# A change to a kernel

A Trainium2 kernel in Tile for eight cores. Each change is traced through the code before it is run; then its result is given, and at the end why.

## The inputs

From the reference program:

~~~python
kernel_name = 'mk_macaron_d1_jaxref_r4_a2a419'
~~~

The reference program's inputs, by name, type and shape, before any split over the cores:

~~~text
L0_attn_x: bfloat16 [4, 2048, 256]
L0_attn_Wq: bfloat16 [256, 256]
L0_attn_bq: bfloat16 [256]
L0_attn_Wk: bfloat16 [256, 256]
L0_attn_bk: bfloat16 [256]
L0_attn_Wv: bfloat16 [256, 256]
L0_attn_bv: bfloat16 [256]
L0_attn_Wo: bfloat16 [256, 256]
L0_attn_bo: bfloat16 [256]
L0_ffn_router_w: bfloat16 [256, 8]
L0_ffn_w1: bfloat16 [256, 1024]
L0_ffn_b1: bfloat16 [1024]
L0_ffn_w2: bfloat16 [1024, 256]
L0_ffn_b2: bfloat16 [256]
~~~

## The kernel

This version passes the check below. Parts that the changes do not touch are left out, as marked.

~~~python
import numpy as np
import ml_dtypes
import concourse.bass as bass
import concourse.tile as tile
from concourse import mybir
from concourse.libnrt import PhysicalAddress, logical_to_physical_core_id
from concourse.kernels.custom_comms.operand import get_peer_info
ACT = mybir.ActivationFunctionType
ALU = mybir.AluOpType
AX = mybir.AxisListType
F32 = mybir.dt.float32
BF = mybir.dt.bfloat16
ET = mybir.EngineType
P = 128
D = 256
NH = 16
NT = 8
CT = 4
CW = CT * P
NF = 8
BLOCKS = ((0, 2), (2, 2), (4, 1), (5, 1), (6, 1), (7, 1))
SCALE = 0.25
EPS = 1e-5
GC0 = 0.7978845608028654
GC1 = 0.044715
HOLD = 1.001
PE_COLS = 1550
ACT_COLS = 400
SHIFT = 20.0
TINY = 1e-36
SUM_MIN = 1e-30
SUM_MAX = 1e33
def input_shard_spec():
    return {"L0_attn_x": (("core_a", "core_b"), "hbm", None)}
def _constants():
    half = 8
    inv = 1.0 / 10000.0 ** (np.arange(half, dtype=np.float32) / half)
    ang = np.outer(np.arange(2048, dtype=np.float32), inv)
    ang = np.concatenate([ang, ang], axis=-1)
    cs = np.concatenate([np.cos(ang), np.sin(ang)], axis=-1).astype(np.float32)
    table = np.zeros((8, 4, 32, 1024), np.float32)
    for r in range(8):
        own = cs[(r % 2) * 1024 : (r % 2 + 1) * 1024]
        own = own.reshape(P, NT, 32).transpose(2, 1, 0).reshape(32, 1024)
        table[r] = own
    ident = np.eye(P, dtype=np.float32).astype(ml_dtypes.bfloat16)
    fold = np.zeros((P, P), np.float32)
    for p in range(P):
        for m in range(P):
            if p // 32 == m // 32 and p % 16 == m % 16:
                fold[p, m] = 1.0
    fold = fold.astype(ml_dtypes.bfloat16)
# ... lines 53 to 63 left out
    spread = spread.reshape(P, 3 * P).astype(ml_dtypes.bfloat16)
    return table.reshape(1024, 1024), np.concatenate([ident, fold, sel.astype(ml_dtypes.bfloat16)], axis=1), spread
def _route(arm, dst_rank):
    rank = arm.logical % 8
    base = arm.logical - rank
    phys = logical_to_physical_core_id(base + dst_rank, arm.pa.node_id)
    info = get_peer_info(arm.pa, PhysicalAddress.from_phys(phys, node_id=arm.pa.node_id))
    return info.peer_pid, info.peer_routing_id, info.peer_dma_mask
def kernel(tc, ins, outs):
    nc = tc.nc
# ... lines 74 to 77 left out
    pid = nc.sync.partition_id()
    x_in = ins["L0_attn_x"][0].rearrange("(p n) d -> p n d", n=NT)
    out_view = outs[0].rearrange("b (h p n) d -> (b h) p n d", h=2, n=NT)
    import contextlib
    with contextlib.ExitStack() as es:
# ... lines 83 to 87 left out
        def ctile(shape, dt, name):
            return cp.tile(shape, dt, name=name, tag=name)
        def pmisc(shape, dt, name):
            return ps_m.tile(shape, dt, name=name, tag="misc")
        def pacc(shape, dt, name):
            return ps_a.tile(shape, dt, name=name, tag="acc")
        def pbig(shape, dt, name):
            return ps_s[-1].tile(shape, dt, name=name, tag="s")
# ... lines 96 to 98 left out
        mats = ctile([P, 2 * P + 68], BF, "mats")
        ident, fold, sel = mats[:, 0:P], mats[:, P : 2 * P], mats[:, 2 * P :]
        w1 = ctile([P, 2, 1024], BF, "w1")
        w2 = ctile([P, NF, D], BF, "w2")
# ... lines 103 to 107 left out
        def wview(k):
            return ins[k].rearrange("(c p) f -> p c f", p=P)
        nc.sync.dma_start(out=xp[0][:, 0:2, :], in_=x_in[:, 0:2, :])
        nc.scalar.dma_start(out=xp[0][:, 2:4, :], in_=x_in[:, 2:4, :])
# ... lines 112 to 114 left out
        nc.scalar.dma_start(out=w1[:], in_=wview("L0_ffn_w1"))
        nc.sync.dma_start(out=b1r[:], in_=ins["L0_ffn_b1"][:].rearrange("(t p) -> t p", p=P))
        nc.sync.dma_start(out=rw[:], in_=wview("L0_ffn_router_w"))
        nc.sync.dma_start(out=wraw["Wv"][:], in_=wview("L0_attn_Wv"))
        nc.sync.dma_start(out=wraw["Wo"][:], in_=wview("L0_attn_Wo"))
        nc.sync.dma_start(out=xp[1][:], in_=x_in[:, CT:, :])
        nc.sync.dma_start(out=w2[:], in_=wview("L0_ffn_w2"))
        nc.sync.dma_start(out=rope[:], in_=d_table[bass.ds(pid * P, P), :])
        spread = ctile([P, 3, P], BF, "spread")
        nc.sync.dma_start(out=spread[:], in_=d_spread[:, :].rearrange("p (k m) -> p k m", k=3))
        for i, k in enumerate(["L0_ffn_b2", "L0_attn_bq", "L0_attn_bk", "L0_attn_bv", "L0_attn_bo"]):
            nc.gpsimd.dma_start(out=rows[0:1, i, :], in_=ins[k][:].unsqueeze(0))
        warm = ctile([P, CW], BF, "warm")
        nc.vector.memset(warm[:], 0.0)
        ones = ctile([1, CW], BF, "ones")
        nc.vector.memset(ones[:], 1.0)
        nhalf = ctile([P, CT], F32, "nhalf")
        nc.gpsimd.memset(nhalf[:], -0.5)
        va = [ctile([P, CT, NH, 32], BF, f"va{c}") for c in range(4)]
        kT = [ctile([P, 4, CW], BF, f"kT{c}") for c in range(4)]
        qT = [ctile([P, 4, CW], BF, f"qT{c}") for c in range(2)]
        b1 = ctile([P, NF], F32, "b1")
        wT = {}
        bqk = {k: ctile([P, 4], F32, f"P{k}") for k in ("bq", "bk")}
        bvb = ctile([P, D], F32, "bvb")
        x1 = [ctile([P, CT, D], F32, f"x1_{c}") for c in range(2)]
        x2 = ctile([P, NT, D], F32, "x2")
        part = [ctile([P, CW], F32, f"part{g}") for g in range(4)]
        early = ctile([P, 16 * (NT - 1) + 3 * P], F32, "early")
        recs = early[:, : 16 * (NT - 1)].rearrange("p (g t j) -> p g t j", g=4, j=4)
        rect = ctile([P, P + 2], F32, "rect")
        woP = ctile([P, 4, D], BF, "woP")
        lim = ctile([P, 4], F32, "lim")
        onec = ctile([P, 1], F32, "onec")
        nc.gpsimd.memset(onec[:], 1.0)
        okc = ctile([1, 1], F32, "okc")
        oks = ctile([1, 8, 1], F32, "oks")
        bad = ctile([1, 1], mybir.dt.int32, "bad")
        euler = ctile([P, 1, 8], F32, "euler")
        nc.gpsimd.memset(euler[:], float(np.e))
        def ln_pair_stats(src, a, b, mv, st, tag, stats=True):
            r = wp.tile([P, 2], F32, name=f"rs{tag}{a}", tag="rs", bufs=6)
            for t in range(a, b) if stats else ():
                nc.vector.bn_stats(st[:, t, :], src[:, t, :])
            for t in range(a, b):
                nc.vector.bn_aggr(mv[:, t, :], st[:, t, :])
            (nc.vector if b - a == 1 else nc.gpsimd).tensor_scalar(r[:, : b - a], mv[:, a:b, 1], EPS, None, op0=ALU.add)
            nc.gpsimd.tensor_tensor(r[:, : b - a], r[:, : b - a], nhalf[:, : b - a], op=ALU.pow)
            return r
        def ln_pair_norm(src, dst, a, b, mv, r):
            for t in range(a, b):
                nc.vector.tensor_scalar(dst[:, t, :], src[:, t, :], mv[:, t, 0:1], r[:, t - a : t - a + 1],
                                  op0=ALU.subtract, op1=ALU.mult)
        def early_sums():
            nc.vector.tensor_reduce(rect[:, P : P + 1], early[:], axis=AX.X, op=ALU.min)
            nc.vector.tensor_reduce(rect[:, P + 1 : P + 2], early[:], axis=AX.X, op=ALU.max)
        def safe_sums():
            nc.vector.tensor_reduce(lim[:, 0:1], rect[:], axis=AX.X, op=ALU.min)
            nc.vector.tensor_reduce(lim[:, 1:2], rect[:], axis=AX.X, op=ALU.max)
            nc.vector.tensor_scalar(lim[:, 2:3], lim[:, 0:1], 1.0 / SUM_MAX, None, op0=ALU.is_ge)
            nc.vector.scalar_tensor_tensor(lim[:, 3:4], lim[:, 1:2], 1.0 / SUM_MIN, lim[:, 2:3],
                                           op0=ALU.is_le, op1=ALU.mult)
        def ln_gen(src, dst, n, tag, before=None, between=None):
            st = wp.tile([P, CT, 6], F32, name=f"st{tag}", tag="st")
            mv = wp.tile([P, CT, 2], F32, name=f"mv{tag}", tag="mv")
            rs = []
            for a in range(0, n, 2):
                b = min(a + 2, n)
                if before is not None:
                    for t in range(a, b):
                        before(t)
                rs.append(ln_pair_stats(src, a, b, mv, st, tag))
                yield 99
            if between is not None:
                between()
            for i, a in enumerate(range(0, n, 2)):
                ln_pair_norm(src, dst, a, min(a + 2, n), mv, rs[i])
                yield 99
        def layernorm(*args, **kw):
            run(ln_gen(*args, **kw))
        work = [0]
        def mm(out, lhsT, rhs, **kw):
            work[0] += rhs.free_size() * rhs.partition_size() // P
            nc.tensor.matmul(out, lhsT=lhsT, rhs=rhs, **kw)
        def tr(out, src, idn):
            work[0] += P
            nc.tensor.transpose(out, src, idn)
        def transpose_gen(src, n, tag, out, pool=None, copy=None):
            w = n * P
            dst = wp.tile([P, 2, w], BF, name=f"tT{tag}", tag=f"tT{n}")
            ps = (pool or pmisc)([P, 2, w], BF, f"tp{tag}")
            for t in range(n):
                if t == 2:
                    yield HOLD
                for c in range(2):
                    tr(ps[:, c, t * P : (t + 1) * P], src[:, t, c * P : (c + 1) * P], ident)
            (copy or nc.vector.tensor_copy)(dst[:], ps[:])
            out.append(dst)
            yield 99
        def transposed(*args, **kw):
            out = []
            run(transpose_gen(*args, out, **kw))
            return out[0]
        def router_mm(xnT, n, tag, lp):
            for t in range(n):
                for c in range(2):
                    mm(lp[:, t, :], lhsT=xnT[:, c, t * P : (t + 1) * P], rhs=rw[:, c, :],
                       start=(c == 0), stop=(c == 1))
            top = wp.tile([P, CT, 8], F32, name=f"rt{tag}", tag="rt")
            d = wp.tile([P, CT, 2], F32, name=f"rd{tag}", tag="rd")
            for t in range(n):
                nc.vector.max(top[:, t, :], lp[:, t, :])
            nc.vector.tensor_tensor(d[:, :n], top[:, :n, 0:2], top[:, :n, 0:1].to_broadcast([P, n, 2]), op=ALU.subtract)
            nc.gpsimd.tensor_tensor(d[:, :n], euler[:, :, 0:2].to_broadcast([P, n, 2]), d[:, :n], op=ALU.pow)
            return d
        def router_w(d, n, tag):
            z = wp.tile([P, CT, 1], F32, name=f"rz{tag}", tag="rz")
            w = wp.tile([P, CT, 1], F32, name=f"rw{tag}", tag="rwt", bufs=4)
            nc.vector.tensor_tensor(z[:, :n], d[:, :n, 0:1], d[:, :n, 1:2], op=ALU.add)
            nc.vector.reciprocal(z[:, :n], z[:, :n])
            nc.vector.scalar_tensor_tensor(d[:, :n], d[:, :n], 0.5, z[:, :n].to_broadcast([P, n, 2]),
                                           op0=ALU.mult, op1=ALU.mult)
            nc.vector.tensor_tensor(w[:, :n], d[:, :n, 0:1], d[:, :n, 1:2], op=ALU.add)
            return w
        def router_last(xnT, lp):
            top = wp.tile([P, 8], F32, name="toplast", tag="toplast", bufs=1)
            d = wp.tile([P, 4], F32, name="dlast", tag="dlast", bufs=1)
            for c in range(2):
                mm(lp[:, 0, :], lhsT=xnT[:, c, :], rhs=rw[:, c, :], start=(c == 0), stop=(c == 1))
            nc.vector.max(top[:], lp[:, 0, :])
            nc.vector.tensor_scalar(d[:, 0:2], top[:, 0:2], top[:, 0:1], None, op0=ALU.subtract)
            nc.gpsimd.tensor_tensor(d[:, 0:2], euler[:, 0, 0:2], d[:, 0:2], op=ALU.pow)
            return d
        def router_last_w(d):
            nc.vector.tensor_scalar(d[:, 2:3], d[:, 0:1], d[:, 1:2], 2.0, op0=ALU.add, op1=ALU.mult)
            nc.vector.reciprocal(d[:, 2:3], d[:, 2:3])
            nc.vector.tensor_scalar(d[:, 3:4], d[:, 1:2], d[:, 2:3], None, op0=ALU.mult)
            w = wp.tile([P, CT, 1], F32, name="wlast", tag="rwt", bufs=4)
            nc.vector.scalar_tensor_tensor(w[:, 0, :], d[:, 0:1], d[:, 2:3], d[:, 3:4], op0=ALU.mult, op1=ALU.add)
            return w
        def ffn2_mm(ps, hT, t):
            mm(ps, lhsT=ones[:, :P], rhs=rows[0:1, 0, :], start=True, stop=False)
            for f in range(NF):
                mm(ps, lhsT=hT[:, f, t * P : (t + 1) * P], rhs=w2[:, f, :], start=False, stop=(f == NF - 1))
                if f % 2 == 1 and f < NF - 1:
                    yield HOLD
        def run(gen):
            for _ in gen:
                pass
        def hidden_direct(xnT, tag, after):
            hT = wp.tile([P, NF, CW], BF, name=f"hT{tag}", tag="hT4", bufs=2)
            for f in range(NF):
                ps = pbig([P, CW], F32, f"hp{tag}{f}")
                for c in range(2):
                    nc.tensor.matmul(ps[:], lhsT=w1[:, c, f * P : (f + 1) * P], rhs=xnT[:, c, :],
                                     start=(c == 0), stop=(c == 1))
                nc.scalar.activation(hT[:, f, :], ps[:], ACT.Gelu_apprx_tanh, bias=b1[:, f : f + 1])
                after(f)
            return hT
        def hidden_last(xnT, tag):
            hT = wp.tile([P, NF, P], BF, name=f"hT{tag}", tag="hT1", bufs=1)
            for a in range(2):
                ps = hidden_bias[a]
                for f in range(4):
                    for c in range(2):
                        mm(ps[:, f, :], lhsT=w1[:, c, (4 * a + f) * P : (4 * a + f + 1) * P], rhs=xnT[:, c, :],
                           start=False, stop=(c == 1 and f == 3))
                nc.scalar.activation(hT[:, 4 * a : 4 * a + 4, :], ps[:], ACT.Gelu_apprx_tanh)
            return hT
# ... lines 284 to 286 left out
        def prep_hidden_bias():
            for a in range(2):
                ps = pbig([P, 4, P], F32, f"hplast{a}")
                mm(ps[:], lhsT=b1r[:], rhs=blk[:, 4 * a : 4 * a + 4, :], start=True, stop=False)
                hidden_bias.append(ps)
        def hidden_tanh(xnT, n, tag, out):
            w = n * P
            hT = wp.tile([P, NF, w], BF, name=f"hT{tag}", tag=f"hT{n}", bufs=2 if n == 4 else 1)
# ... lines 295 to 297 left out
            if npair == 1:
# ... lines 299 to 310 left out
                v = wp.tile([P, s, w], BF, name=f"gv{tag}", tag="gv")
# ... lines 312 to 316 left out
                th = wp.tile([P, s, w], BF, name=f"gt{tag}", tag="gt")
# ... lines 318 to 326 left out
            def span(p):
                return hT[:, p * s : (p + 1) * s, :]
            def square(p, a):
                if a == 0:
                    vs[p] = wp.tile([P, s, w], BF, name=f"gv{tag}{p}", tag="gv")
                h = hT[:, p * s + a * k : p * s + (a + 1) * k, :]
                nc.gpsimd.tensor_tensor(vs[p][:, a * k : (a + 1) * k, :], h, h, op=ALU.mult)
            def cubic(p):
                nc.vector.tensor_scalar(vs[p][:], vs[p][:], GC1, 1.0, op0=ALU.mult, op1=ALU.add)
                nc.vector.tensor_tensor(vs[p][:], vs[p][:], span(p), op=ALU.mult)
            def tanh(p):
                ths[p] = wp.tile([P, s, w], BF, name=f"gt{tag}{p}", tag="gt")
                nc.scalar.activation(ths[p][:], vs[p][:], ACT.Tanh, scale=GC0)
                work[0] -= ACT_COLS
            def finish(p):
                nc.vector.tensor_scalar(ths[p][:], ths[p][:], 1.0, 0.5, op0=ALU.add, op1=ALU.mult)
                nc.vector.tensor_tensor(span(p), ths[p][:], span(p), op=ALU.mult)
# ... lines 344 to 375 left out
        def prep_weight(ps, k):
            for i in range(2):
                for o in range(2):
                    tr(ps[:, i, o * P : (o + 1) * P], wraw[k][:, o, i * P : (i + 1) * P], ident)
        def prep_qk(k):
            ps = pbig([P, 2, D], BF, f"wps{k}")
            prep_weight(ps, k)
            t = ctile([P, 2, NH, 32], BF, f"T{k}")
            v = ps[:].rearrange("p c (h d) -> p c h d", d=16)
            nc.scalar.copy(t[:, :, :, 0:16], v)
            nc.scalar.activation(t[:, :, :, 16:24], v[:, :, :, 8:16], ACT.Copy, scale=-1.0)
            nc.scalar.copy(t[:, :, :, 24:32], v[:, :, :, 0:8])
            wT[k] = t
        def prep_vo():
            ps = pbig([P, 2, 2, D], BF, "wpsvo")
            t = ctile([P, 2, 2, D], BF, "Tvo")
            for i, k in enumerate(("Wv", "Wo")):
                prep_weight(ps[:, i], k)
                wT[k] = t[:, i]
            nc.vector.tensor_copy(t[:], ps[:])
        def prep_bias_rows():
            for i, k in ((1, "bq"), (2, "bk")):
                t = ctile([1, NH, 32], BF, f"T{k}")
                v = rows[0:1, i, :].rearrange("p (h d) -> p h d", d=16)
                nc.gpsimd.tensor_copy(t[:, :, 0:16], v)
                nc.gpsimd.tensor_scalar(t[:, :, 16:24], v[:, :, 8:16], -1.0, None, op0=ALU.mult)
                nc.gpsimd.tensor_copy(t[:, :, 24:32], v[:, :, 0:8])
                wT[k] = t
        def prep_bias():
            ps = pacc([P, 8 + D], F32, "bps")
            for i, k in ((0, "bq"), (1, "bk")):
                for g in range(4):
                    mm(ps[:, 4 * i + g : 4 * i + g + 1], lhsT=wT[k][0:1, 4 * g : 4 * g + 4, :],
                                     rhs=ones[0:1, 0:1], start=True, stop=True)
            mm(ps[:, 8:], lhsT=ones[0:1, :P], rhs=rows[0:1, 3, :], start=True, stop=True)
            def evacuate():
                nc.vector.tensor_copy(bqk["bq"][:], ps[:, 0:4])
                nc.vector.tensor_copy(bqk["bk"][:], ps[:, 4:8])
                nc.vector.tensor_copy(bvb[:], ps[:, 8:])
            return evacuate
        def proj_mm(w, g, xnT, ps):
            for i in range(2):
                mm(ps[:], lhsT=wT[w][:, i, 4 * g : 4 * g + 4, :], rhs=xnT[:, i, :],
                                 start=(i == 0), stop=(i == 1))
                if i == 0:
                    yield HOLD
        def k_group(c, g, xnT, pool):
            ps = pool([P, CW], F32, f"pk{c}{g}")
            yield from proj_mm("Wk", g, xnT, ps)
            nc.vector.scalar_tensor_tensor(kT[c][:, g, :], ps[:], bqk["bk"][:, g : g + 1],
                                           rope[:, c * CW : (c + 1) * CW], op0=ALU.add, op1=ALU.mult)
            yield 199
        def q_group_a(c, g, xnT, pool, out):
            ps = pool([P, CW], F32, f"pq{c}{g}")
            yield from proj_mm("Wq", g, xnT, ps)
            r = wp.tile([P, CW], BF, name=f"rp{c}{g}", tag="rp")
            nc.vector.scalar_tensor_tensor(r[:], ps[:], bqk["bq"][:, g : g + 1],
                                           rope[:, c * CW : (c + 1) * CW], op0=ALU.add, op1=ALU.mult)
            out.append(r)
        def q_group_b(c, g, r, pool, copy):
            ps = pool([P, CW], F32, f"pf{c}{g}")
            mm(ps[:], lhsT=fold, rhs=r[:], start=True, stop=True)
            copy(qT[c][:, g, :], ps[:])
        def q_group(c, g, xnT, pool):
            out = []
            yield from q_group_a(c, g, xnT, pool, out)
            yield 199
            q_group_b(c, g, out[0], pool, nc.vector.tensor_copy)
            yield 199
        def v_proj(c, xnT, pools):
            for t0, pool in ((0, pools[0]), (2, pools[1])):
                ps = pool([P, 2, D], F32, f"pv{c}{t0}")
                for b in range(2):
# ... lines 449 to 451 left out
                    for i in range(2):
                        mm(ps[:, b, :], lhsT=xnT[:, i, t * P : (t + 1) * P], rhs=wT["Wv"][:, i, :],
                                         start=(i == 0), stop=(i == 1))
                for b in range(2):
                    nc.vector.tensor_tensor(va[c][:, t0 + b, :, 0:16], ps[:, b, :].rearrange("p (h d) -> p h d", d=16),
                                            bvb[:].rearrange("p (h d) -> p h d", d=16), op=ALU.add)
                yield 199
        def exchange(c):
            with tc.collective(replica_groups=[list(range(8))], shared_outs=[kT[2 + c][:], va[2 + c][:]], sems=1,
                               alternate_barrier_sems=True) as cc:
                (recv,) = cc.sems
                for arm in tc.SwitchCoreId([ET.Pool], n=128):
                    peer_pid, rid, mask = _route(arm, (arm.logical % 8) ^ 1)
                    cc.remote_dma(kT[2 + c][:], kT[c][:], remote_sem=recv, pid=peer_pid, routing_id=rid, dma_engine_mask=mask)
                    cc.remote_dma(va[2 + c][:], va[c][:], remote_sem=recv, pid=peer_pid, routing_id=rid, dma_engine_mask=mask)
                    n = 2 * bin(mask).count("1")
                    cc.wait_inc(recv, n, acquire=[kT[2 + c][:], va[2 + c][:]])
        def share_flag():
            with tc.collective(replica_groups=[list(range(8))], shared_outs=[oks[:]], sems=1) as cc:
                (recv,) = cc.sems
                cc.remote_dma_broadcast_einops(oks[:], okc[:], remote_sem=recv, repeat="R p f -> S p R f")
                cc.wait_inc(recv, 16, acquire=[oks[:]])
        def gather(y, rbuf, t0, n, last=False, redo=False):
            q = nc.gpsimd if redo else nc.sync
            (nc.scalar if last else q).dma_start(out=out_view[0][:, t0 : t0 + n, :], in_=y[:])
            with tc.collective(replica_groups=[list(range(8))], shared_outs=[rbuf[:]], sems=1,
                               alternate_barrier_sems=True) as cc:
                (recv,) = cc.sems
                for arm in tc.SwitchCoreId([ET.Pool, ET.SP], n=128):
                    rank = arm.logical % 8
                    if rank == 0:
# ... lines 483 to 489 left out
                        q.dma_start(out=out_view[1:8, :, t0 : t0 + n, :].rearrange("r p n d -> p r n d"), in_=rbuf[:])
                    else:
                        peer_pid, rid, mask = _route(arm, 0)
                        cc.remote_dma(rbuf[:, rank - 1], y[:], remote_sem=recv, pid=peer_pid, routing_id=rid,
                                      dma_engine_mask=mask)
        def mk_tiles():
            units = []
            def seg(name, q0, n, kts, partial):
                m = 512 // n
                for g in range(4):
                    for i in range(0, len(kts), m):
                        for j in range(4):
                            units.append(dict(seg=name, q0=q0, n=n, g=g, j=j, kts=kts[i : i + m], first=i == 0,
                                              last=i + m >= len(kts), partial=partial, id=len(units)))
            seg(0, 0, 512, list(range(0, 4)), 0)
            seg(1, 0, 512, list(range(8, 12)), 1)
            for t0, n in BLOCKS:
                kts = list(range(4, 8)) + list(range(12, 16)) if t0 < CT else list(range(16))
                seg(2 + t0, t0 * P, n * P, kts, 2 if t0 < CT else None)
            return [dict(id=i // 3, units=units[i : i + 3]) for i in range(0, len(units), 3)]
        tiles = mk_tiles()
        acc_now = [None]
        def emit_qk(b, extra=0):
            s = pbig([P, 3, CW], F32, f"s{b['id']}")
            for x in range(extra):
                nc.tensor.matmul(s[:, x % 3, :], lhsT=warm[:, :P], rhs=warm[:], start=True, stop=True)
            for m in range(4):
                for x, u in enumerate(b["units"]):
                    if m >= len(u["kts"]):
                        continue
                    n, g, j = u["n"], u["g"], u["j"]
                    kc, kk = divmod(u["kts"][m], CT)
                    nc.tensor.matmul(s[:, x, m * n : (m + 1) * n],
                                     lhsT=kT[kc][32 * j : 32 * j + 32, g, kk * P : (kk + 1) * P],
                                     rhs=qT[u["q0"] // CW][32 * j : 32 * j + 32, g, u["q0"] % CW : u["q0"] % CW + n],
                                     start=True, stop=True, tile_position=(32 * j, 0))
            b["s"] = s
        def emit_exp(b):
            k = len(b["units"])
            pt = ptp.tile([P, 3, CW], BF, name=f"p{b['id']}", tag="pt")
            nc.scalar.activation(pt[:, :k, :], b["s"][:, :k, :], ACT.Exp, scale=SCALE, bias=-SHIFT)
            for x, u in enumerate(b["units"]):
                u["p"] = pt[:, x, :]
        def emit_pv(units):
            if units[0]["first"] and units[0]["j"] == 0:
                acc_now[0] = ps_a.tile([P, CW], F32, name=f"acc{units[0]['id']}", tag="acc")
            acc = acc_now[0]
            for m in range(4):
                for u in units:
                    if m >= len(u["kts"]):
                        continue
                    n, g, j = u["n"], u["g"], u["j"]
                    kc, kk = divmod(u["kts"][m], CT)
                    nc.tensor.matmul(acc[32 * j : 32 * j + 32, :n], lhsT=va[kc][:, kk, 4 * g + j, :],
                                     rhs=u["p"][:, m * n : (m + 1) * n],
                                     start=(u["first"] and m == 0), stop=(u["last"] and m == len(u["kts"]) - 1),
                                     tile_position=(0, 32 * j))
            u = units[-1]
            if not (u["last"] and u["j"] == 3):
                return None
            n, g = u["n"], u["g"]
            with tc.high_priority():
                if u["partial"] == 0:
                    nc.vector.tensor_copy(part[g][:], acc[:])
                    return None
                if u["partial"] == 1:
                    nc.vector.tensor_tensor(part[g][:], acc[:], part[g][:], op=ALU.add)
                    return None
                fin = wp.tile([P, 2 * P], BF, name=f"fin{u['id']}", tag="fin", bufs=4)
                if u["partial"] == 2:
                    nc.vector.scalar_tensor_tensor(fin[:, :n], acc[:, :n], TINY, part[g][:, u["q0"] : u["q0"] + n],
                                                   op0=ALU.add, op1=ALU.add)
                else:
                    nc.vector.tensor_scalar(fin[:, :n], acc[:, :n], TINY, None, op0=ALU.add)
                return fin
        ctx_of = {}
        done_g = {}
        def norm_gen(fin, t0, n, g, name):
            if g == 0:
                ctx_of[t0] = wp.tile([P, n, D], BF, name=f"ctx{name}", tag=f"ctxq{t0}", bufs=1)
            ctx = ctx_of[t0]
            yield 99
            ps = pmisc([P, n, 68], F32, f"nz{name}{g}")
            for t in range(n):
                mm(ps[:, t, :], lhsT=fin[:, t * P : (t + 1) * P], rhs=sel, start=True, stop=True)
            rec = recs[:, g, t0 : t0 + n, :]
            nc.vector.reciprocal(rec, ps[:, :, 64:68])
            nc.vector.tensor_tensor(
                ctx[:, :, g * 64 : (g + 1) * 64].rearrange("p t (j d) -> p t j d", d=16),
                ps[:, :, 0:64].rearrange("p t (j d) -> p t j d", d=16),
                rec.unsqueeze(3).to_broadcast([P, n, 4, 16]), op=ALU.mult)
            done_g[t0] = done_g.get(t0, 0) + 1
        def norm_last(fin, g):
            yield 99
            ps = pmisc([P, P], F32, f"nzl{g}")
            mm(ps[:], lhsT=spread[:, 0, :], rhs=fin[:, :P], start=True, stop=True)
            at = 16 * (NT - 1) + g * P
            if g == 0:
                ctx_of["T"] = wp.tile([P, 4, P], BF, name="ctxT", tag="anT", bufs=1)
            ctxT = ctx_of["T"]
            rec = early[:, at : at + P] if g < 3 else rect[:, :P]
            nc.vector.reciprocal(rec, ps[:])
            nc.vector.tensor_tensor(ctxT[:, g, :], fin[:, :P], rec, op=ALU.mult)
            done_g[NT - 1] = g + 1
        def project_last(ps):
            ctxT = ctx_of["T"]
            mm(ps, lhsT=ones[:, :P], rhs=rows[0:1, 4, :], start=True, stop=False)
            for g in range(3):
                mm(ps, lhsT=ctxT[:, g, :], rhs=woP[:, g, :], start=False, stop=False)
        def spread_wo():
            for i in range(2):
                ps = pmisc([P, 2, D], F32, f"wop{i}")
                for b in range(2):
                    mm(ps[:, b, :], lhsT=spread[:, 1 + b, :], rhs=wT["Wo"][:, i, :], start=True, stop=True)
                    if b == 0:
                        yield HOLD
                nc.vector.tensor_copy(woP[:, 2 * i : 2 * i + 2, :], ps[:])
                yield 99
        def warm_up(ps, n):
            for i in range(n):
                mm(ps[:], lhsT=warm[:, :P], rhs=warm[:], start=True, stop=True)
        def exact_head(t, g, j, dst):
            rows_j = slice(32 * j, 32 * j + 32)
            tag = f"e{t}{g}{j}"
            mx = wp.tile([P, 4], F32, name=f"mx{tag}", tag="mx")
            ss = []
            for x in range(2):
                s = pbig([P, 2, CW], F32, f"s{tag}{x}")
                for y in range(2):
                    mm(s[:, y, :], lhsT=qT[t // CT][rows_j, g, (t % CT) * P : (t % CT + 1) * P],
                                     rhs=kT[2 * x + y][rows_j, g, :], start=True, stop=True, tile_position=(32 * j, 0))
                nc.vector.tensor_reduce(mx[:, x : x + 1], s[:].rearrange("p a w -> p (a w)"), axis=AX.X, op=ALU.max)
                ss.append(s)
            nc.vector.tensor_tensor(mx[:, 2:3], mx[:, 0:1], mx[:, 1:2], op=ALU.max)
            nc.vector.tensor_scalar(mx[:, 3:4], mx[:, 2:3], -SCALE, None, op0=ALU.mult)
            acc = pacc([P, 32], F32, f"acc{tag}")
            for x in range(2):
                pt = ptp.tile([P, 2, CW], BF, name=f"p{tag}{x}", tag="pt")
                nc.scalar.activation(pt[:], ss[x][:], ACT.Exp, scale=SCALE, bias=mx[:, 3:4])
                tp = pmisc([P, 2, CW], BF, f"tp{tag}{x}")
                for kt in range(8):
                    c, kk = divmod(kt, CT)
                    tr(tp[:, c, kk * P : (kk + 1) * P], pt[:, c, kk * P : (kk + 1) * P], ident)
                pT = ptp.tile([P, 2, CW], BF, name=f"pT{tag}{x}", tag="pt")
                nc.vector.tensor_copy(pT[:], tp[:])
                for kt in range(8):
                    c, kk = divmod(kt, CT)
                    mm(acc[:], lhsT=pT[:, c, kk * P : (kk + 1) * P], rhs=va[2 * x + c][:, kk, 4 * g + j, :],
                                     start=(x == 0 and kt == 0), stop=(x == 1 and kt == 7))
            nc.vector.reciprocal(mx[:, 0:1], acc[:, 16:17])
            nc.vector.tensor_scalar(dst, acc[:, 0:16], mx[:, 0:1], None, op0=ALU.mult)
        def finish_gen(t0, n, last, rbuf, mark=""):
            tag = f"q{t0}{mark}"
            if last:
                ps = tail_po[0]
                mm(ps, lhsT=ctx_of["T"][:, 3, :], rhs=woP[:, 3, :], start=False, stop=True)
                nc.vector.tensor_tensor(x2[:, t0, :], ps, x1[t0 // CT][:, t0 % CT, :], op=ALU.add)
                yield 99
            else:
                out = []
                yield from transpose_gen(ctx_of[t0], n, f"c{tag}", out)
                cT = out[0]
            for a in range(0, n, 2) if not last else ():
                k = min(2, n - a)
                ps = pmisc([P, k, D], F32, f"po{tag}{a}")
                for b in range(k):
                    t = a + b
                    mm(ps[:, b, :], lhsT=ones[:, :P], rhs=rows[0:1, 4, :], start=True, stop=False)
                    for i in range(2):
                        mm(ps[:, b, :], lhsT=cT[:, i, t * P : (t + 1) * P], rhs=wT["Wo"][:, i, :],
                                         start=False, stop=(i == 1))
                    if b < k - 1:
                        yield HOLD
                T = t0 + a
                nc.vector.tensor_tensor(x2[:, T : T + k, :], ps[:], x1[T // CT][:, T % CT : T % CT + k, :], op=ALU.add)
                yield 199 if a + 2 < n else 99
            if last:
                prep_hidden_bias()
                warm_up(tail_ps[0], 6)
            src = x2[:, t0 : t0 + n, :]
            xn = wp.tile([P, n, D], BF, name=f"xn{tag}", tag=f"xn{n}", bufs=2 if n == 4 else 1)
            yield from ln_gen(src, xn, n, tag, between=safe_sums if last else None)
            if last:
                xnT = transposed(xn, n, tag)
                lp = pmisc([P, CT, 8], F32, f"lp{tag}")
                d = router_last(xnT, lp)
                hT = hidden_last(xnT, tag)
                w = router_last_w(d)
                cnt = pacc([1, 1], F32, "cnt")
                mm(cnt[:], lhsT=lim[:, 3:4], rhs=onec[:], start=True, stop=True)
                nc.scalar.copy(okc[:], cnt[:])
                share_flag()
            else:
                out = []
                yield from transpose_gen(xn, n, tag, out)
                xnT = out[0]
                lp = pmisc([P, CT, 8], F32, f"lp{tag}")
                d = router_mm(xnT, n, tag, lp)
                yield 99
                out = []
                yield from hidden_tanh(xnT, n, tag, out)
                hT = out[0]
                w = router_w(d, n, tag)
            y = wp.tile([P, n, D], BF, name=f"y{tag}", tag=f"yq{t0}", bufs=1)
            for t in range(n):
                ps = pmisc([P, D], F32, f"fp{tag}{t}")
                yield from ffn2_mm(ps[:], hT, t)
                nc.vector.scalar_tensor_tensor(y[:, t, :], ps[:], w[:, t, :], x2[:, t0 + t, :],
                                               op0=ALU.mult, op1=ALU.add)
                yield 99
            gather(y, rbuf, t0, n, last, bool(mark))
        def chunk1_gen(hT, wl):
            w = wl[0]
# ... lines 703 to 713 left out
            xn = wp.tile([P, CT, D], BF, name="anB", tag="xn4", bufs=2)
# ... lines 715 to 726 left out
        with tc.manual_schedule(engines={ET.PE, ET.Activation, ET.DVE, ET.Pool}):
# ... lines 728 to 730 left out
            ffn_ps = [ps_f.tile([P, k, D], F32, name=f"ff{i}", tag=f"ff{i}") for i, k in enumerate((2, 1, 1))]
            wps = pacc([P, CW], F32, "warmps")
            dummy = wp.tile([P, 1], F32, name="dummy", tag="dummy", bufs=1)
            nc.scalar.activation(dummy[:], warm[:, 0:1], ACT.Gelu_apprx_tanh)
            warm_up(wps, 8)
            def bias2(i):
                k = 2 if i == 0 else 1
                nc.tensor.matmul(ffn_ps[i][:], lhsT=ones[:, :P], rhs=rows[0:1, 0:1, :].to_broadcast([1, k, D]),
                                 start=True, stop=False)
            pss = [ffn_ps[max(t - 1, 0)][:, t % 2 if t < 2 else 0, :] for t in range(CT)]
            def half_transpose(src, dst, ps, h, copy):
                for t in range(2 * h, 2 * h + 2):
                    for c in range(2):
                        nc.tensor.transpose(ps[:, c, (t % 2) * P : (t % 2 + 1) * P], src[:, t, c * P : (c + 1) * P], ident)
                copy(dst[:, :, h * 2 * P : (h + 1) * 2 * P], ps[:])
            xn = wp.tile([P, CT, D], BF, name="xnA", tag="xn4", bufs=2)
            st = wp.tile([P, CT, 6], F32, name="stA", tag="st")
            mv = wp.tile([P, CT, 2], F32, name="mvA", tag="mv")
            xnT = wp.tile([P, 2, CW], BF, name="tTA", tag="tT4")
# ... lines 750 to 765 left out
            def ffn2_f(hT, f, t):
                nc.tensor.matmul(pss[t], lhsT=hT[:, f, t * P : (t + 1) * P], rhs=w2[:, f, :],
                                 start=False, stop=(f == NF - 1 and t > 0))
            keep = {}
            xnB = wp.tile([P, CT, D], BF, name="xnB", tag="xn4", bufs=2)
            def after(f):
# ... lines 772 to 777 left out
                if f == 3:
                    keep["evac"]()
                    stB = wp.tile([P, CT, 6], F32, name="stB", tag="st")
                    mvB = wp.tile([P, CT, 2], F32, name="mvB", tag="mv")
# ... lines 782 to 796 left out
            def residual(t):
                nc.vector.scalar_tensor_tensor(x1[0][:, t, :], pss[t], w[:, t, :], xp[0][:, t, :],
                                               op0=ALU.mult, op1=ALU.add)
            xn = wp.tile([P, CT, D], BF, name="anA", tag="anA", bufs=1)
            an = wp.tile([P, 2, CW], BF, name="anT", tag="anT", bufs=1)
            sta = wp.tile([P, CT, 6], F32, name="sta", tag="st")
            mva = wp.tile([P, CT, 2], F32, name="mva", tag="mv")
# ... lines 804 to 807 left out
            rl = {t: wp.tile([P, 2], F32, name=f"rsa{t}", tag="rs", bufs=6) for t in (2, 3)}
            def last_aggr(t):
                nc.vector.bn_aggr(mva[:, t, :], sta[:, t, :])
            def last_rstd(t):
                nc.vector.tensor_scalar(rl[t][:, 0:1], mva[:, t, 1:2], EPS, None, op0=ALU.add)
                nc.gpsimd.tensor_tensor(rl[t][:, 0:1], rl[t][:, 0:1], nhalf[:, 0:1], op=ALU.pow)
            residual(2)
            nc.vector.bn_stats(sta[:, 2, :], x1[0][:, 2, :])
# ... lines 816 to 826 left out
            def after_b(f):
                if f == 3:
                    half_transpose(xn, an, pmisc([P, 2, 2 * P], BF, "tpa0"), 0, nc.vector.tensor_copy)
                if f == 4:
                    half_transpose(xn, an, pacc([P, 2, 2 * P], BF, "tpa1"), 1, nc.vector.tensor_copy)
                if f == 6:
                    run(q_group_a(0, 0, an, pmisc, rq))
                if f == 7:
                    run(k_group(0, 0, an, pacc))
                    q_group_b(0, 0, rq[0], pmisc, nc.vector.tensor_copy)
            hB = hidden_direct(xnTB, "B", after_b)
            nc.scalar.activation(dummy[:], nhalf[:, 0:1], ACT.Exp)
            start_pool.close()
            ps_s.append(es.enter_context(tc.psum_pool(name="ps_s", bufs=2, reuse_waits="tile")))
            emit_qk(tiles[0])
            emit_exp(tiles[0])
            run(v_proj(0, an, (pmisc, pacc)))
            def router_b_gen():
                lp = pmisc([P, CT, 8], F32, "lpB")
                d = router_mm(xnTB, CT, "B", lp)
                yield 99
                yield 99
                yield 99
                wB.append(router_w(d, CT, "B"))
                yield 99
            wB = []
            def start_gen():
                yield from k_group(0, 1, an, pmisc)
                yield from q_group(0, 1, an, pmisc)
                yield from k_group(0, 2, an, pmisc)
                yield from q_group(0, 2, an, pmisc)
                yield from k_group(0, 3, an, pmisc)
                exchange(0)
                yield from q_group(0, 3, an, pmisc)
            queue = [start_gen(), router_b_gen(), chunk1_gen(hB, wB), spread_wo()]
            safe = [True]
            debt = [0]
            def dummies():
                debt[0] = max(debt[0] + PE_COLS - 3 * CW // 2 - work[0], -CW // 2)
                work[0] = 0
                extra = min(max(round(debt[0] / CW), 0), 3)
                debt[0] -= extra * CW
                return extra
            skip = [0]
            turn = [0]
            def pump(budget):
                if skip[0]:
                    skip[0] -= 1
                    return
                while queue and budget > 0:
                    try:
                        cost = next(queue[0])
                        safe[0] = cost != HOLD
                        if cost == 199:
                            turn[0] ^= 1
                        skip[0] = 1 if cost == 299 or (cost == 199 and turn[0] == 0) else 0
                        budget -= cost
                    except StopIteration:
                        safe[0] = True
                        queue.pop(0)
            def pump_norm():
                if norms and safe[0]:
                    started[0] = next(norms[0], None) is not None
                    if not started[0]:
                        norms.pop(0)
                        skip[0] = 0
                        return True
                return False
            seg_t = {2 + t0: (t0, n) for t0, n in BLOCKS}
            norms = []
            started = [False]
            todo = []
            def step_pv():
                g = (todo[0]["seg"], todo[0]["g"])
                units = []
                while todo and (todo[0]["seg"], todo[0]["g"]) == g and len(units) < 4:
                    units.append(todo.pop(0))
                fin = emit_pv(units)
                if fin is not None:
                    u = units[-1]
                    t0, n = seg_t[u["seg"]]
                    norms.append(norm_gen(fin, t0, n, u["g"], f"n{t0}") if t0 < NT - 1 else norm_last(fin, u["g"]))
                    if u["g"] == 3:
                        def late(t0=t0, n=n, direct=(t0 == 7)):
                            while done_g.get(t0, 0) < 4:
                                yield 99
                            yield from finish_gen(t0, n, direct, rbufs[t0])
                        queue.append(late())
            for k, b in enumerate(tiles):
                if k > 0:
                    emit_exp(b)
                if k + 1 < len(tiles):
                    emit_qk(tiles[k + 1], dummies())
                else:
                    pre = pbig([P, 2, CW], F32, "preps")
                    project_last(pre[:, 0, :D])
                    tail_po.append(pre[:, 0, :D])
                    early_sums()
                    warm_up(pre[:, 1], 2)
                if todo:
                    step_pv()
                if not pump_norm():
                    pump(2)
                todo.extend(b["units"])
            while todo:
                step_pv()
            tail_ps.append(pacc([P, CW], F32, "tailps"))
            nc.scalar.activation(dummy[:], nhalf[:, 0:1], ACT.Gelu_apprx_tanh)
            while norms:
                pump_norm()
                if not safe[0]:
                    pump(1)
            warm_up(pre[:, 1], 1)
            while queue:
                pump(1000)
            nc.vector.tensor_reduce(lim[0:1, 0:1], oks[:].rearrange("p r f -> p (r f)"), axis=AX.X, op=ALU.min)
            nc.vector.tensor_scalar(bad[:], lim[0:1, 0:1], P - 0.5, None, op0=ALU.is_lt)
        unsafe = nc.values_load(bad[:], min_val=0, max_val=1)
        with tc.If(unsafe != 0, preferred_fallthrough_block=False):
            for t in range(NT):
                t0, n = next((a, b) for a, b in BLOCKS if a <= t < a + b)
                if t == t0:
                    ctx_of[t0] = wp.tile([P, n, D], BF, name=f"ctxr{t0}", tag=f"ctxq{t0}", bufs=1)
                for h in range(NH):
                    g, j = divmod(h, 4)
                    exact_head(t, g, j, ctx_of[t0][:, t - t0, h * 16 : h * 16 + 16])
                if t == t0 + n - 1:
                    run(finish_gen(t0, n, False, rbufs[t0], "r"))
~~~

## The check

Each version is built for the chip and then run in the instruction-level simulator with its race detector on. The run must end, and the outputs must be finite and agree with the reference within bounds. A version can fail by a data race, a semaphore race, a deadlock, NaN or inf, wrong values, a read of memory that it has not written, or a refusal by the build. The simulator fills memory that was never written with NaN and refuses most reads of bytes that still belong to an earlier tile. Tile gives a tile its slot at its first write; tiles of one tag take their slots in the order in which the code first writes them, while other ready work may be reordered; a deadlock over slots is found when the kernel is built. The race detector takes semaphore waits and drains, with what follows from them, as order. Queue order serves between TensorE's matmuls and transposes, except in the row-tile case below; on another engine it does not order a compute instruction's write after an earlier compute instruction's read, whatever the distance. It also counts as data races, when nothing orders them, two engines on one PSUM bank and 32-partition quadrant, reads included; two matmuls from different row tiles of one tiling mode into one bank and quadrant; and two Pool instructions in which different Q7 cores both read or both write the same 16 partitions, the cores being counted from each operand's start partition. A wait on an engine's compute instruction covers its earlier compute instructions. Most reads of SBUF or PSUM bytes last written under another tensor's name are refused, padding included.

## Change 1, to the kernel above

~~~diff
--- before.py
+++ after.py
@@ -142,7 +142,11 @@
         part = [ctile([P, CW], F32, f"part{g}") for g in range(4)]
         early = ctile([P, 16 * (NT - 1) + 3 * P], F32, "early")
         recs = early[:, : 16 * (NT - 1)].rearrange("p (g t j) -> p g t j", g=4, j=4)
-        rect = ctile([P, P + 2], F32, "rect")
+        rect = ctile([P, 6], F32, "rect")
+        recl = ctile([P, 4], BF, "recl")
+        recb = ctile([P, P], F32, "recb")
+        tiny = ctile([1, 4], BF, "tiny")
+        nc.gpsimd.memset(tiny[:], TINY)
         woP = ctile([P, 4, D], BF, "woP")
         lim = ctile([P, 4], F32, "lim")
         onec = ctile([P, 1], F32, "onec")
@@ -166,9 +170,10 @@
                 nc.vector.tensor_scalar(dst[:, t, :], src[:, t, :], mv[:, t, 0:1], r[:, t - a : t - a + 1],
                                   op0=ALU.subtract, op1=ALU.mult)
         def early_sums():
-            nc.vector.tensor_reduce(rect[:, P : P + 1], early[:], axis=AX.X, op=ALU.min)
-            nc.vector.tensor_reduce(rect[:, P + 1 : P + 2], early[:], axis=AX.X, op=ALU.max)
+            nc.vector.tensor_reduce(rect[:, 4:5], early[:], axis=AX.X, op=ALU.min)
+            nc.vector.tensor_reduce(rect[:, 5:6], early[:], axis=AX.X, op=ALU.max)
         def safe_sums():
+            nc.vector.tensor_copy(rect[:, 0:4], recl[:])
             nc.vector.tensor_reduce(lim[:, 0:1], rect[:], axis=AX.X, op=ALU.min)
             nc.vector.tensor_reduce(lim[:, 1:2], rect[:], axis=AX.X, op=ALU.max)
             nc.vector.tensor_scalar(lim[:, 2:3], lim[:, 0:1], 1.0 / SUM_MAX, None, op0=ALU.is_ge)
@@ -548,6 +553,8 @@
             if not (u["last"] and u["j"] == 3):
                 return None
             n, g = u["n"], u["g"]
+            if u["seg"] == NT + 1 and g == 3:
+                return acc
             with tc.high_priority():
                 if u["partial"] == 0:
                     nc.vector.tensor_copy(part[g][:], acc[:])
@@ -587,10 +594,34 @@
             if g == 0:
                 ctx_of["T"] = wp.tile([P, 4, P], BF, name="ctxT", tag="anT", bufs=1)
             ctxT = ctx_of["T"]
-            rec = early[:, at : at + P] if g < 3 else rect[:, :P]
+            rec = early[:, at : at + P]
             nc.vector.reciprocal(rec, ps[:])
             nc.vector.tensor_tensor(ctxT[:, g, :], fin[:, :P], rec, op=ALU.mult)
             done_g[NT - 1] = g + 1
+        last_sums = []
+        pending = []
+        def sum_last(units):
+            pending.extend(units)
+            if done_g.get(NT - 1, 0) < 3:
+                return
+            if not last_sums:
+                last_sums.append(pmisc([P, 4], F32, "sums"))
+                mm(last_sums[0][:], lhsT=ones[:, :P], rhs=tiny[:], start=True, stop=False)
+            while pending:
+                u = pending.pop(0)
+                for m in range(4):
+                    end = u["last"] and u["j"] == 3 and m == 3
+                    mm(last_sums[0][:, u["j"] : u["j"] + 1], lhsT=u["p"][:, m * P : (m + 1) * P],
+                       rhs=va[0][:, 0, 0, 16:17], start=False, stop=end)
+            if end:
+                with nc.allow_low_precision(reason="operand of a bf16 matmul"):
+                    nc.vector.reciprocal(recl[:], last_sums[0][:])
+        def normalize_last(acc, ps, dps):
+            mm(ps, lhsT=recl[:].unsqueeze(2).to_broadcast([P, 4, 32]), rhs=ident, start=True, stop=True)
+            nc.vector.tensor_copy(recb[:], ps)
+            nc.vector.tensor_tensor(ctx_of["T"][:, 3, :], acc[:, :P], recb[:], op=ALU.mult)
+            warm_up(dps, 1)
+            done_g[NT - 1] = 4
         def project_last(ps):
             ctxT = ctx_of["T"]
             mm(ps, lhsT=ones[:, :P], rhs=rows[0:1, 4, :], start=True, stop=False)
@@ -901,24 +932,30 @@
                 units = []
                 while todo and (todo[0]["seg"], todo[0]["g"]) == g and len(units) < 4:
                     units.append(todo.pop(0))
+                final = units[0]["seg"] == NT + 1 and units[0]["g"] == 3
+                if final:
+                    sum_last(units)
                 fin = emit_pv(units)
-                if fin is not None:
+                if fin is not None and final:
+                    normalize_last(fin, pre[:, 2, :P], pre[:, 1])
+                elif fin is not None:
                     u = units[-1]
                     t0, n = seg_t[u["seg"]]
                     norms.append(norm_gen(fin, t0, n, u["g"], f"n{t0}") if t0 < NT - 1 else norm_last(fin, u["g"]))
-                    if u["g"] == 3:
+                    if u["g"] == (3 if t0 < NT - 1 else 2):
                         def late(t0=t0, n=n, direct=(t0 == 7)):
                             while done_g.get(t0, 0) < 4:
                                 yield 99
                             yield from finish_gen(t0, n, direct, rbufs[t0])
                         queue.append(late())
+            pre = None
             for k, b in enumerate(tiles):
                 if k > 0:
                     emit_exp(b)
                 if k + 1 < len(tiles):
                     emit_qk(tiles[k + 1], dummies())
                 else:
-                    pre = pbig([P, 2, CW], F32, "preps")
+                    pre = pbig([P, 3, CW], F32, "preps")
                     project_last(pre[:, 0, :D])
                     tail_po.append(pre[:, 0, :D])
                     early_sums()
@@ -936,7 +973,6 @@
                 pump_norm()
                 if not safe[0]:
                     pump(1)
-            warm_up(pre[:, 1], 1)
             while queue:
                 pump(1000)
             nc.vector.tensor_reduce(lim[0:1, 0:1], oks[:].rearrange("p r f -> p (r f)"), axis=AX.X, op=ALU.min)
~~~

### Trace

1. The diff, in order.
 - `rect` shrinks to [P, 6]; new SBUF tiles are `recl` [P, 4] bf16, `recb` [P, P] fp32 and `tiny` [1, 4] bf16 with a Pool memset.
 - `early_sums` writes `rect` columns 4 and 5; `safe_sums` first copies `recl` to columns 0:4.
 - `emit_pv` returns the PSUM `acc` itself for segment 9, g=3.
 - `norm_last` keeps only the `early` destination.
 - New `sum_last` uses a "misc" PSUM tile, `pending`, the `pt` tiles and `va[0]`; new `normalize_last` uses `pre` bank 2.
 - `step_pv` calls both; `late` for t0=7 is queued at g=2.
 - `pre` becomes [P, 3, CW]; one late `warm_up` is removed.

2. Limit tiles. Who writes all of `rect` before it is reduced? `early_sums` writes 4:5 and 5:6 in the last tile iteration, and `tensor_copy(rect[:, 0:4], recl[:])` writes the rest. `early` is 112+384 columns. Blocks up to t0=6 fill the first 112, and g=0..2 of `norm_last` fill 112..495. With g=3 no longer going there, the index `at : at + P` never passes 496. Every byte has a writer.

3. Units. Eight segments of 64 units give 512, so 171 tiles, the last with 2 units. Segment 9 is units 448 to 511, and g=3 is 496 to 511. Running `step_pv`: iteration 150 pops 447; 151 pops 448-451; 152 pops 452-455; 155 ends g=0; 160 ends g=1; 166 pops only 495 and ends g=2, leaving 496 and 497. Iteration 167 pops 496-499, 168 pops 500-503, 169 pops 504-506, 170 pops 507-509, and the drain loop pops 510 and 511.

4. When does `sums` open? `norm_last` for g=2 is appended in 166; its first `next` gives 99 and a pump follows. In 168, if `safe[0]` holds, the second `next` completes it, so `done_g[7]` = 3 with no pump. Therefore `sum_last` in 167 and 168 only extends `pending`, and in 169 it opens `sums` and drains 11 units. It is held until the reciprocal in the drain loop.

5. Accumulation flags. The K=1 matmul of `ones` and `tiny` with `start=True` writes all four columns. The later matmuls use `start=False` into column j. The Trainium skill's PSUM page says a first matmul clears the bank's bits and sets those it writes, and later ones add where the bit is set. No other start touches this bank while `sums` is live. `end` is true only for unit 511, m=3; `pending` is never empty when the loop starts, so `end` is bound.

6. Operands. `u["p"][:, m*P:(m+1)*P]` is keys by queries, and `va[0][:, 0, 0, 16:17]` is [128, 1]. `exact_head` treats column 16 as the sum column, so it holds ones; the filling line is left out. The output is query by 1, summed over 16 key tiles per j. That is the softmax sum of head j.

7. Do the delayed reads lose their `pt` slot? Tile 165's `pt` is now last read by PE in 169 instead of 167. If the pool has four slots, exp 169 waits for these matmuls. PE reaches them after `emit_qk(170)`, which needs only exp 168's release of its `s` slot. Neither depends on exp 169. There is no cycle.

8. `normalize_last`. The stationary operand is [128 queries, 4x32] with a zero inner step, the moving one is `ident`, so out[32j+x, q] = recl[q, j], exactly the rows of `acc`. Both are bf16. The output lies in `pre` bank 2; the open projection group is in bank 0 and the warm matmuls are in bank 1. Its `start=True` cannot clear bank 0's bits. `pre` still fits the tag's three banks. DVE reads PSUM once per instruction: `ps` into `recb`, then `acc` with SBUF `recb`. `pre` is bound before the only call that evaluates it, since `acc` comes back only after unit 511.

9. Numbers. `TINY` 1e-36 is a normal bf16 value, and its reciprocal 1e36 fits. A bf16 reciprocal costs under 0.4 percent on four heads of one tile, next to bf16 contexts already in use. The reciprocal is inside `allow_low_precision`. Dropping `fin` and its TINY changes the normal numerator by nothing visible.

10. Slots of "misc". `ps_s` has bufs=2 of three banks, which is six of eight; `acc` and `misc` share the other two, so `misc` appears to have one slot. Does any other `misc` tile get written between the opening in 169 and the reciprocal? `norms` is empty from 169 on. Pumps in 169 and 170 could advance `finish_gen(6)`, whose `misc` write would wait for `sums`, while the final sums stand behind it on PE: a deadlock.

11. Count for `finish_gen(6)`. Its `late` is queued in 150, and its last norm completes in 151. Pumps follow in 152-155, 157-160 and 162-166: 13, if no skip falls there and the queue has no backlog. The generator needs: transpose 1, projection 1, layer norm 2, transpose 1, router 1, then `hidden_tanh`, then `ffn2_mm` in 2 (three HOLDs, then 99). That is 8 plus `hidden_tanh`, so five steps there still fit. Those yields are partly left out, so this stays open by count. The gate `done_g.get(NT - 1, 0) < 3` postpones the opening, and once block 6 is finished `late` for t0=7 only yields 99 until `done_g` is 4.

12. Tail. `reciprocal` precedes the recl matmul on data, and `normalize_last` sets `done_g` to 4 before the final queue drain, so `finish_gen(7)` follows with `ctxT[:, 3]` written. `tailps` takes the `acc` slot after DVE reads it, and PE has nothing earlier that waits on it. The removed `warm_up` carried only filler into bank 1. The `safe_sums` call comes after `recl` is written. Tile supplies the DVE-to-PE waits for the new SBUF tiles.

13. SBUF grows by about `recb` less the old `rect` and two tiny tiles, which is little.

14. Weighing. No certain fault shows in values, flags, banks or operands. The riskiest new access is the long hold of the single `misc` slot by `sums`; the gate on `done_g` and the 13 pumps before it appear to close it, short of the unseen yields. Forecast: a pass, with a slot deadlock as the alternative.

Verdict before the run: it passes the check (chance of passing: 69 in 100).

### Result

The version was refused by the build.

~~~text
AssertionError: matmul: the stationary operand (lhsT) lowers to [[4, 128], [1, 4], [0, 32]], which must be a [K, M] pattern with exactly one free dimension (got 3 dims including the partition dim); slice or rearrange lhsT so its free dims merge (the compiler back end: "RHS AP can only have one free dimension")
~~~

## Trying a fix

The build refuses a matmul whose stationary operand lowers to [[4, 128], [1, 4], [0, 32]]: 128 partitions with step 4, then 4 values with step 1, then 32 repeats with step 0. That is `recl[:].unsqueeze(2).to_broadcast([P, 4, 32])` in the new `normalize_last`; the row step of 4 is the width of `recl`. A step of 0 followed outwards by a step of 1 cannot merge into one free dimension, so K by M with M = 128 is never formed. The repair must supply the 128 repeated values as stored, contiguous columns. VectorE can spread `recl` into a [P, 4, 32] tile, whose free dims merge, while `recl` stays four columns for `safe_sums`. The stationary operands in `sum_last`, `ones[:, :P]` and slices of `u["p"]`, already have one free dimension.

~~~diff
--- before.py
+++ after.py
@@ -146,4 +146,5 @@
         recl = ctile([P, 4], BF, "recl")
         recb = ctile([P, P], F32, "recb")
+        recw = ctile([P, 4, 32], BF, "recw")
         tiny = ctile([1, 4], BF, "tiny")
         nc.gpsimd.memset(tiny[:], TINY)
@@ -618,5 +619,6 @@
                     nc.vector.reciprocal(recl[:], last_sums[0][:])
         def normalize_last(acc, ps, dps):
-            mm(ps, lhsT=recl[:].unsqueeze(2).to_broadcast([P, 4, 32]), rhs=ident, start=True, stop=True)
+            nc.vector.tensor_copy(recw[:], recl[:].unsqueeze(2).to_broadcast([P, 4, 32]))
+            mm(ps, lhsT=recw[:], rhs=ident, start=True, stop=True)
             nc.vector.tensor_copy(recb[:], ps)
             nc.vector.tensor_tensor(ctx_of["T"][:, 3, :], acc[:, :P], recb[:], op=ALU.mult)
~~~

`recw` has steps 32 and 1 over 4 and 32, which merge to 128 contiguous columns, as `wT[k][0:1, 4 * g : 4 * g + 4, :]` already does. The copy keeps bf16 values exactly, and Tile orders reciprocal, copy and matmul. SBUF grows by 256 bytes per partition. The refusal may have hidden a deadlock: `sums` holds the misc slot while block 6 might still need it, which rests partly on left-out yields. A pass is likelier. Chance of passing: 77 in 100.

The patched version passed the check.

The run confirms that storing the spread columns in `recw` cures the refusal, and that no slot deadlock, and no race that the simulator's detector reports, stood behind it in this version; the patched version was not run on a chip. The try said that the values must be stored as contiguous columns; that is one way to meet the message, which asks only for free dims that merge into one. The patch adds one VectorE copy between the reciprocal and the matmul, and 256 bytes per partition. The change's own course is kept, and no other printed line needs the same mending.

## Why change 1 failed

Free dimensions with counts above 1, as the 4 and 32 here, merge into one only when the outer step equals the inner step times the inner count. For the broadcast that product is 0 x 32 = 0 under an outer step of 1. The rule of one free dimension comes from the message itself. Before the change, the last group's sums were spread with `lhsT=spread[:, 0, :]`, a plain slice with one free dimension, so the question did not arise.

On a chip. The build refuses this version, so no program exists and nothing reaches a chip.

The trace in hindsight. Step 8 went wrong. It wrote the operand out as "[128 queries, 4x32] with a zero inner step", worked out the values correctly, and approved it on dtype alone ("Both are bf16"). It assumed that a stationary operand may have any number of free dimensions. The printed passing code hints at the need to ask: `lhsT=wT[k][0:1, 4 * g : 4 * g + 4, :]` is indexed with two free dimensions, but over `[1, NH, 32]` their steps are 32 and 1, and 1 x 32 = 32, so they merge. The multi-dimensional broadcast in `bias2` is on `rhs`, the moving side, and its `lhsT` is a plain slice.

Step 3's counts stand: before the pop in iteration 150 `todo` holds units 447 to 449, and 448 opens a new group, so 447 goes alone; the pop in 166 takes 495 alone in the same way. The slot deadlock that steps 10 and 11 left open did not occur in the patched version. Step 14's "No certain fault shows in values, flags, banks or operands" falls with step 8.

To carry over. When a change gives a matmul a new stationary operand by a slice, a rearrange or a broadcast, write out its [step, count] pairs and check that the free dimensions merge into one; a zero inner step under a nonzero outer step is one case that cannot.
